# A change to a kernel

A Trainium2 kernel in Tile. Each change is traced through the code before it is run; then its result is given, and at the end why.

## The inputs

From the reference program:

~~~python
kernel_name = 'mk_xattn_ffn_d1_seqx_r4_12dc73'
~~~

The reference program's inputs, by name, type and shape:

~~~text
x: float32 [32, 128, 256]
ctx_768: float32 [32, 128, 192]
L0_xattn_Wq: float32 [256, 1024]
L0_xattn_Wk: float32 [192, 1024]
L0_xattn_Wv: float32 [192, 1024]
L0_xattn_Wo: float32 [1024, 256]
L0_xattn_bo: float32 [256]
L0_ffn_Wg: float32 [256, 8]
L0_ffn_bg: float32 [8]
L0_ffn_W1: float32 [8, 256, 1024]
L0_ffn_b1: float32 [8, 1024]
L0_ffn_W2: float32 [8, 1024, 256]
L0_ffn_b2: float32 [8, 256]
L0_ffn_gamma: float32 [256]
L0_ffn_beta: float32 [256]
~~~

## The kernel

This version passes the check below.

~~~python
import math
from contextlib import ExitStack
import concourse.bass as bass
import concourse.tile as tile
from concourse import mybir
from concourse.bass import ts
from concourse.masks import make_identity, make_upper_triangular
from concourse._compat import with_exitstack
F32 = mybir.dt.float32
AF = mybir.ActivationFunctionType
ALU = mybir.AluOpType
AX = mybir.AxisListType
PSUM = bass.MemoryType.PSUM
P = 128
HEADS = 16
DH = 64
NE = 8
LN_EPS = 1e-5
CAP = 4096
@with_exitstack
def kernel_body(
    ctx: ExitStack,
    tc: tile.TileContext,
    x: bass.AP,
    cx: bass.AP,
    wq: bass.AP,
    wk: bass.AP,
    wv: bass.AP,
    wo: bass.AP,
    bo: bass.AP,
    wg: bass.AP,
    bg: bass.AP,
    w1: bass.AP,
    b1: bass.AP,
    w2: bass.AP,
    b2: bass.AP,
    gamma: bass.AP,
    beta: bass.AP,
    out: bass.AP,
):
    nc = tc.nc
    NB, S, D = x.shape
    DC = cx.shape[2]
    INNER = wq.shape[1]
    HID = w1.shape[2]
    TB = 4
    NBLK = NB // TB
    TOK = TB * S
    KD = D // P
    CK = 96
    KC = DC // CK
    NHP = HEADS // 2
    NHC = HID // P
    HALF = INNER // 2
    NTOK = NB * S
    NFULL = (2 * NTOK - NE * 255 + 255) // 256
    NPART = (2 * NTOK - NFULL * 256) // P + NE - 1
    OLD = NBLK // 2
    EARLY = (2 * OLD * TOK - NE) // 256 + NE
    AHEAD = 6
    assert AHEAD <= (2 * OLD * TOK - NE * 255 + 255) // 256
    SLOTS = 12 * CAP
    const = ctx.enter_context(tc.tile_pool(name="const", bufs=1))
    keep = ctx.enter_context(tc.tile_pool(name="keep", bufs=1))
    ident = const.tile([P, P], F32, name="ident")
    make_identity(nc, ident)
    mhalf = const.tile([P, TB], F32, name="mhalf")
    nc.gpsimd.memset(mhalf, -0.5)
    euler = const.tile([P, TB], F32, name="euler")
    nc.gpsimd.memset(euler, math.e)
    rev = const.tile([P, NE], F32, name="rev")
    nc.gpsimd.iota(
        rev, pattern=[[-1, NE]], base=NE, channel_multiplier=0, allow_small_or_imprecise_dtypes=True
    )
    U32 = mybir.dt.int32
    lower = const.tile([P, P], F32, name="lower")
    make_upper_triangular(nc, lower, val=1.0, diag=False)
    ones = const.tile([P, P], F32, name="ones")
    nc.gpsimd.memset(ones, 1.0)
    ebase = const.tile([P, NE], F32, name="ebase")
    nc.gpsimd.iota(
        ebase, pattern=[[CAP, NE]], base=0, channel_multiplier=0, allow_small_or_imprecise_dtypes=True
    )
    tokid = const.tile([P, NB], U32, name="tokid")
    nc.gpsimd.iota(tokid, pattern=[[S, NB]], base=0, channel_multiplier=1)
    spare = const.tile([P, P, 2], U32, name="spare")
    nc.gpsimd.memset(spare, 0)
    nc.gpsimd.iota(spare[:, :, 0], pattern=[[1, P]], base=NTOK, channel_multiplier=0)
    zrow = const.tile([P, D], F32, name="zrow")
    nc.gpsimd.memset(zrow, 0.0)
    dram = ctx.enter_context(tc.tile_pool(name="dram", bufs=1, space=bass.MemoryType.DRAM))
    slots = dram.tile([SLOTS, 2], U32, name="slots")
    xrows = dram.tile([NTOK + P, D], F32, name="xrows")
    total = dram.tile([NTOK + P, D], F32, name="total")
    BW = NHC + D
    biases = dram.tile([NE, P, BW], F32, name="biases")
    def block(t, blk):
        return t[blk * TOK : (blk + 1) * TOK, :].rearrange("(t s) d -> s t d", s=S)
    DATA = mybir.DependencyInfo(mybir.DependencyClass.Sync, mybir.DependencyReason.DATA)
    placed, prefill = [], []
    def place_slots(at, info):
        s = nc.gpsimd.indirect_dma_start(
            out=slots, out_offset=bass.IndirectOffsetOnAxis(ap=at, axis=0), in_=info, in_offset=None
        )
        nc.gpsimd.memset(apart, 0.0)
        for p in placed:
            tc.declare_no_dep(s.ins, p.ins, reason="rows of their own")
        tc.add_manual_dep(s.ins, prefill[0].ins.name, DATA, reason="spare tokens first")
        placed.append(s)
    xres = [keep.tile([P, TB, D], F32, name=f"xres{i}", tag=f"xres{i}") for i in range(NBLK)]
    apart = keep.tile([1, 1], F32, name="apart")
    taken = keep.tile([P, NE], F32, name="taken")
    taken_old = keep.tile([P, NE], F32, name="taken_old")
    nc.gpsimd.memset(taken, 0.0)
    def tile_stats(pool, src, mv, t):
        st = pool.tile([P, 6], F32, name="bnst", tag="bnst")
        nc.vector.bn_stats(st, src[:, t, :])
        nc.vector.bn_aggr(mv[:, t, :], st)
    def deviation(pool, mv, rstd):
        ve = pool.tile([P, TB], F32, name="ve", tag="ve")
        nc.vector.tensor_scalar_add(ve, mv[:, :, 1], LN_EPS)
        nc.gpsimd.tensor_tensor(rstd, ve, mhalf, ALU.pow)
    def layer_stats(pool, src, mv, rstd):
        for t in range(TB):
            tile_stats(pool, src, mv, t)
        deviation(pool, mv, rstd)
    ET = mybir.EngineType
    aw = ctx.enter_context(tc.tile_pool(name="aw", bufs=1))
    a2 = ctx.enter_context(tc.tile_pool(name="a2", bufs=2))
    a4 = ctx.enter_context(tc.tile_pool(name="a4", bufs=4))
    sm = ctx.enter_context(tc.tile_pool(name="sm", bufs=2))
    tp = ctx.enter_context(tc.tile_pool(name="tp", bufs=1))
    f3 = ctx.enter_context(tc.tile_pool(name="f3", bufs=3))
    fs = ctx.enter_context(tc.tile_pool(name="fs", bufs=4))
    ps = ctx.enter_context(tc.tile_pool(name="ps", bufs=8, space=PSUM))
    def bank(name):
        return ps.tile([P, TB, P], F32, name=name, tag="bank")
    def flat(t):
        return t.rearrange("p t s -> p (t s)")
    NG = 2 * NE
    NRUN = NFULL + NPART
    WHO, ROWS, WEIGHTS = 6, 4, 2
    def steps(n, by, name, base=0):
        t = tp.tile([P, n], F32, name=name)
        nc.gpsimd.iota(
            t, pattern=[[by, n]], base=base, channel_multiplier=0, allow_small_or_imprecise_dtypes=True
        )
        return t
    upto = tp.tile([P, NG, NG], F32, name="upto")
    nc.gpsimd.memset(upto, 1.0)
    nc.gpsimd.affine_select(
        out=upto, in_=upto, pattern=[[1, NG], [-1, NG]], compare_op=ALU.is_ge, fill=0.0, base=0, channel_multiplier=0
    )
    region = tp.tile([P, 2, NE], F32, name="region")
    nc.gpsimd.iota(
        region, pattern=[[0, 2], [CAP, NE]], base=0, channel_multiplier=0, allow_small_or_imprecise_dtypes=True
    )
    starts = steps(CAP // 256, 256, "starts")
    by256 = steps(CAP // 256, 256, "by256", 256)
    by128 = steps(CAP // P, P, "by128")
    indices = steps(max(NFULL, NPART), 1, "indices")
    def at_rows(t, n, e):
        return t.unsqueeze(1).to_broadcast([P, n, e])
    def at_cols(t, n, e):
        return t.unsqueeze(2).to_broadcast([P, n, e])
    def new(n, name, size=None):
        return tp.tile([P, size or n], F32, name=name, tag=f"t_{name}")[:, :n]
    def pair(name):
        return tp.tile([P, 2, NE], F32, name=name, tag=f"t_{name}")
    def line(t):
        return t.rearrange("p c e -> p (c e)")
    def how_many(x, marks, op, name):
        n = marks.shape[1]
        hit = tp.tile([P, NE, n], F32, name=f"{name}_hit", tag=f"t_hit{n}")
        nc.vector.tensor_tensor(hit, at_cols(x, NE, n), at_rows(marks, NE, n), op)
        r = new(NE, name)
        nc.vector.tensor_reduce(r, hit, AX.X, ALU.add)
        return r
    def spans(x, g):
        m = tp.tile([P, g, g], F32, name="spans", tag=f"t_spans{g}")
        nc.vector.tensor_tensor(m, upto[:, :g, :g], at_rows(x, g, g), ALU.mult)
        ends = new(g, f"ends{g}")
        nc.vector.tensor_reduce(ends, m, AX.X, ALU.add)
        begins = new(g, f"begins{g}")
        nc.vector.tensor_tensor(begins, ends, x, ALU.subtract)
        return begins, ends
    def fill(rows, g, begins, ends, add, size):
        n = rows.shape[1]
        idx = indices[:, :n]
        over = tp.tile([P, n, g], F32, name="over", tag=f"t_over{n}")
        nc.vector.tensor_tensor(over, at_rows(ends, n, g), at_cols(idx, n, g), ALU.is_le)
        its = new(n, f"its{n}")
        nc.vector.tensor_reduce(its, over, AX.X, ALU.add)
        mine = tp.tile([P, n, g], F32, name="mine", tag=f"t_mine{n}")
        nc.vector.tensor_tensor(mine, at_rows(begins, n, g), at_cols(idx, n, g), ALU.is_le)
        nc.vector.tensor_tensor(mine, mine, over, ALU.subtract)
        nc.vector.tensor_tensor(mine, mine, at_rows(add, n, g), ALU.mult)
        base = new(n, f"base{n}")
        nc.vector.tensor_reduce(base, mine, AX.X, ALU.add)
        nc.vector.scalar_tensor_tensor(rows, idx, float(size), base, ALU.mult, ALU.add)
        return its
    def full_runs(count, old, table, used):
        n = table.shape[1]
        whole = how_many(count, by256, ALU.is_ge, "whole")
        each = pair("each")
        nc.vector.tensor_tensor(each[:, 0, :], old, whole, ALU.min)
        nc.vector.tensor_tensor(each[:, 0, :], each[:, 0, :], used, ALU.subtract)
        nc.vector.tensor_tensor(whole, whole, used, ALU.subtract)
        nc.vector.tensor_tensor(each[:, 1, :], whole, each[:, 0, :], ALU.subtract)
        begins, ends = spans(line(each), NG)
        add = pair("add")
        nc.vector.scalar_tensor_tensor(line(add), begins, -256.0, line(region), ALU.mult, ALU.add)
        nc.vector.scalar_tensor_tensor(add[:, 1, :], each[:, 0, :], 256.0, add[:, 1, :], ALU.mult, ALU.add)
        for c in range(2):
            nc.vector.scalar_tensor_tensor(add[:, c, :], used, 256.0, add[:, c, :], ALU.mult, ALU.add)
        yield
        its = fill(table[:, :, 0], NG, begins, ends, line(add), 256)
        second = new(n, f"second{n}")
        nc.vector.tensor_scalar(second, its, float(NE), -float(NE), ALU.is_ge, ALU.mult)
        nc.vector.tensor_tensor(table[:, :, 1], its, second, ALU.add)
        took = pair("took")
        nc.vector.tensor_scalar(line(took), begins, -1.0, float(n), ALU.mult, ALU.add)
        nc.vector.tensor_scalar_max(line(took), line(took), 0.0)
        nc.vector.tensor_tensor(line(took), line(took), line(each), ALU.min)
        now = new(NE, "used")
        nc.vector.tensor_tensor(now, took[:, 0, :], took[:, 1, :], ALU.add)
        nc.vector.tensor_tensor(now, now, used, ALU.add)
        yield
        return now
    def counted(parts):
        pc = flat(bank("pcount"))
        counts = pair("counts")
        for c, t in enumerate(parts):
            nc.tensor.matmul(pc[:, ts(c, NE)], lhsT=ones, rhs=t, start=True, stop=True)
        n = len(parts) * NE
        nc.vector.tensor_copy(line(counts)[:, :n], pc[:, :n])
        return counts
    tables = []
    def done(table):
        t = tp.tile([P, table.shape[1], 2], U32, name="tabi", tag=f"t_tabi{len(tables)}")
        nc.vector.tensor_copy(t, table)
        tables.append(t)
    NREST = NFULL - AHEAD
    order = [(0, i, 2) for i in range(AHEAD)]
    longs = [(1, i, 2) for i in range(EARLY - AHEAD)]
    shorts = [(1, NREST + i, 1) for i in range(NPART)]
    while shorts:
        order.append(shorts.pop(0))
        if len(shorts) > len(longs):
            order.append(shorts.pop(0))
        if longs:
            order.append(longs.pop(0))
    order += longs
    order += [(1, i, 2) for i in range(EARLY - AHEAD, NREST)]
    old = tp.tile([P, NE], F32, name="old")
    def first_runs(result):
        count = counted((taken_old,))[:, 0, :]
        nc.vector.tensor_copy(old, how_many(count, starts, ALU.is_gt, "old_now"))
        yield
        whole = how_many(count, by256, ALU.is_ge, "whole")
        begins, ends = spans(whole, NE)
        add = new(NE, "add128")
        nc.vector.scalar_tensor_tensor(add, begins, -256.0, ebase, ALU.mult, ALU.add)
        yield
        table = tp.tile([P, AHEAD, 2], F32, name="table0")
        its = fill(table[:, :, 0], NE, begins, ends, add, 256)
        yield
        nc.vector.tensor_copy(table[:, :, 1], its)
        used = new(NE, "now")
        nc.vector.tensor_scalar(used, begins, -1.0, float(AHEAD), ALU.mult, ALU.add)
        nc.vector.tensor_scalar_max(used, used, 0.0)
        nc.vector.tensor_tensor(used, used, whole, ALU.min)
        done(table)
        result.append(used)
        yield
    def all_runs(used):
        count = counted((taken,))[:, 0, :]
        table = tp.tile([P, NRUN - AHEAD, 2], F32, name="table1")
        used = yield from full_runs(count, old, table[:, :NREST, :], used)
        left = new(NE, "left")
        nc.vector.scalar_tensor_tensor(left, used, -256.0, count, ALU.mult, ALU.add)
        part = how_many(left, by128, ALU.is_gt, "part")
        begins, ends = spans(part, NE)
        add = new(NE, "add128")
        nc.vector.scalar_tensor_tensor(add, begins, -float(P), ebase, ALU.mult, ALU.add)
        nc.vector.scalar_tensor_tensor(add, used, 256.0, add, ALU.mult, ALU.add)
        rows = table[:, NREST:, :]
        its = fill(rows[:, :, 0], NE, begins, ends, add, P)
        none = new(NPART, "none")
        nc.vector.tensor_scalar(none, its, float(NE), float(NE * CAP), ALU.is_ge, ALU.mult)
        nc.vector.tensor_tensor(rows[:, :, 0], rows[:, :, 0], none, ALU.add)
        nc.vector.tensor_scalar_min(rows[:, :, 1], its, float(NE - 1))
        done(table)
        yield
    whos, weights, rows_of, turned, hiddens = {}, {}, {}, {}, {}
    def fetch_who(m):
        k, i, nt = order[m]
        row = nc.sync.value_load(tables[k][0:1, i, 0:1], min_val=0, max_val=SLOTS - 256)
        who = f3.tile([P, nt, 2], U32, name=f"who{m}", tag="who", bufs=10)
        got = nc.sync.dma_start(
            out=who, in_=slots[bass.ds(row, nt * P), :].rearrange("(t p) c -> p t c", p=P)
        )
        while placed:
            tc.add_manual_dep(got.ins, placed.pop().ins.name, DATA, reason="all slots are placed")
        whos[m] = who
    def fetch_weights(m):
        k, i, nt = order[m]
        e = nc.sync.value_load(tables[k][0:1, i, 1:2], min_val=0, max_val=NE - 1)
        if m % 3 == 1:
            w1t = a2.tile([P, KD, HID], F32, name=f"w1_{m}", tag="v")
            w2t = a2.tile([P, NHC, D], F32, name=f"w2_{m}", tag="v")
        else:
            both = a2.tile([P, 2, KD * HID], F32, name=f"w_{m}", tag="oT")
            w1t = both[:, 0, :].rearrange("p (k h) -> p k h", k=KD)
            w2t = both[:, 1, :].rearrange("p (c d) -> p c d", c=NHC)
        nc.sync.dma_start(out=w1t, in_=w1[bass.ds(e, 1)].rearrange("o (k p) h -> p (o k) h", p=P))
        bt = f3.tile([P, BW], F32, name=f"b_{m}", tag="b")
        nc.sync.dma_start(out=bt, in_=biases[bass.ds(e, 1)].rearrange("o p f -> (o p) f"))
        nc.sync.dma_start(out=w2t, in_=w2[bass.ds(e, 1)].rearrange("o (k p) d -> p (o k) d", p=P))
        weights[m] = w1t, bt, w2t
    def reach(rows, m):
        return rows[: OLD * TOK, :] if m < AHEAD else rows
    def fetch_rows(m):
        nt = order[m][2]
        if m < 2:
            if m == 0:
                rows_of["pair"] = a2.tile([P, 2, nt, D], F32, name="xg_pair", tag="xnT")
            xg = rows_of["pair"][:, m]
        else:
            xg = a4.tile([P, nt, D], F32, name=f"xg{m}", tag=("pr", "prT")[m % 2])
        for t in range(nt):
            nc.gpsimd.indirect_dma_start(
                out=xg[:, t, :],
                out_offset=None,
                in_=reach(xrows, m),
                in_offset=bass.IndirectOffsetOnAxis(ap=whos[m][:, t, 0:1], axis=0),
            )
        rows_of[m] = xg
    def turn(m):
        nt, xg = order[m][2], rows_of.pop(m)
        px = flat(bank("px"))
        for k in range(KD):
            for t in range(nt):
                j = k * nt + t
                nc.tensor.transpose(px[:, ts(j, P)], xg[:, t, ts(k, P)], ident)
        xT = a2.tile([P, KD, nt * P], F32, name=f"xT{m}", tag="kT")
        nc.vector.tensor_copy(xT.rearrange("p k s -> p (k s)"), px[:, : KD * nt * P])
        turned[m] = xT
    def hidden(m, then=None, at=0):
        nt, xT = order[m][2], turned.pop(m)
        w1t, bt, w2t = weights[m]
        tag, half = ("ctx", "cT")[m % 2], NHC // 2
        hT = [a2.tile([P, half, nt * P], F32, name=f"hT{m}_{i}", tag=tag) for i in range(2)]
        for c in range(NHC):
            ph = flat(bank("ph"))
            for k in range(KD):
                nc.tensor.matmul(
                    ph[:, : nt * P], lhsT=w1t[:, k, ts(c, P)], rhs=xT[:, k, :], start=(k == 0), stop=(k == KD - 1)
                )
            nc.scalar.activation(hT[c // half][:, c % half, :], ph[:, : nt * P], AF.Gelu, bias=bt[:, c : c + 1])
            if c == at and then is not None:
                then()
        hiddens[m] = hT
    added, early = [], []
    def outputs(m, then=None):
        nt, who, hT = order[m][2], whos.pop(m), hiddens.pop(m)
        mine = []
        w1t, bt, w2t = weights.pop(m)
        for t in range(nt):
            py = flat(bank("py"))
            for c in range(NHC):
                nc.tensor.matmul(
                    py[:, :D],
                    lhsT=hT[c // (NHC // 2)][:, c % (NHC // 2), ts(t, P)],
                    rhs=w2t[:, c, :],
                    start=(c == 0),
                    stop=(c == NHC - 1),
                )
            y = f3.tile([P, D], F32, name=f"y{m}_{t}", tag="y")
            nc.vector.tensor_tensor(y, py[:, :D], bt[:, NHC:], ALU.add)
            nc.vector.tensor_scalar(y, y, who[:, t, 1:2].bitcast(F32), None, ALU.mult)
            if t > 0:
                nc.gpsimd.memset(apart, 0.0)
            add = nc.gpsimd.indirect_dma_start(
                out=reach(total, m),
                out_offset=bass.IndirectOffsetOnAxis(ap=who[:, t, 0:1], axis=0),
                in_=y,
                in_offset=None,
                compute_op=ALU.add,
            )
            for other in mine:
                tc.declare_no_dep(add.ins, other.ins, reason="tokens of their own")
            for other in added:
                tc.add_manual_dep(add.ins, other.ins.name, DATA, reason="the run before")
            if m >= NRUN - 2:
                for other in early:
                    tc.declare_no_dep(add.ins, other.ins, reason="no tokens of the first blocks")
            mine.append(add)
            if t == 0 and then is not None:
                then()
        added[:] = mine
    NQ = NHP // 2
    KL = DC - P
    ctx.enter_context(tc.manual_schedule(engines={ET.PE, ET.DVE, ET.Activation, ET.Pool, ET.SP}))
    ctxs = {}
    def load_ctx(blk):
        t = a2.tile([P, TB, 2 * P], F32, name=f"ctx{blk}", tag="ctx")
        src = cx[ts(blk, TB)].rearrange("b s d -> s b d")
        nc.sync.dma_start(out=t[:, :, :DC], in_=src)
        nc.sync.dma_start(out=t[:, :, DC:], in_=src[:, :, P:])
        ctxs[blk] = t
    def load_x(blk):
        nc.sync.dma_start(out=xres[blk], in_=x[ts(blk, TB)].rearrange("b s d -> s b d"))
    wkm = aw.tile([P, INNER], F32, name="wkm")
    wkl = aw.tile([P, NQ, P], F32, name="wkl")
    wvm = aw.tile([P, INNER], F32, name="wvm")
    wvl = aw.tile([P, INNER], F32, name="wvl")
    wq_sb = aw.tile([P, KD, INNER], F32, name="wq_sb")
    wo_sb = aw.tile([P, NHP, D], F32, name="wo_sb")
    GW = P // TB
    wg_sb = aw.tile([P, KD, GW], F32, name="wg_sb")
    bo_sb = aw.tile([P, D], F32, name="bo_sb")
    bg_sb = aw.tile([P, NE], F32, name="bg_sb")
    first, second = slice(0, HALF), slice(HALF, INNER)
    wqr = wq.rearrange("(k p) i -> p k i", p=P)
    wkr = wk[P:, :].rearrange("p (q c i) -> c p q i", c=2, i=P)
    def load_wv(half, queue):
        for j in range(2):
            queue.dma_start(out=wvl[ts(j, KL), half], in_=wv[P:, half])
        queue.dma_start(out=wvm[:, half], in_=wv[:P, half])
    load_ctx(0)
    for j in range(2):
        nc.scalar.dma_start(out=wkl[ts(j, KL)], in_=wkr[j])
    nc.scalar.dma_start(out=wkm[:, first], in_=wk[:P, first])
    load_wv(first, nc.scalar)
    load_x(0)
    nc.sync.dma_start(out=wq_sb[:, :, first], in_=wqr[:, :, first])
    load_wv(second, nc.sync)
    nc.sync.dma_start(out=wkm[:, second], in_=wk[:P, second])
    nc.sync.dma_start(out=wq_sb[:, :, second], in_=wqr[:, :, second])
    load_x(1)
    load_ctx(1)
    nc.sync.dma_start(out=bo_sb, in_=bo.partition_broadcast(P))
    nc.sync.dma_start(out=wo_sb, in_=wo.rearrange("(k p) d -> p k d", p=P))
    nc.gpsimd.memset(wg_sb, 0.0)
    nc.sync.dma_start(out=wg_sb[:, :, :NE], in_=wg.rearrange("(k p) e -> p k e", p=P))
    nc.sync.dma_start(out=bg_sb, in_=bg.partition_broadcast(P))
    prefill.append(nc.sync.dma_start(
        out=slots.rearrange("(p r k) c -> p r k c", p=P, k=P),
        in_=spare.unsqueeze(1).to_broadcast([P, SLOTS // P // P, P, 2]),
    ))
    nc.sync.dma_start(out=xrows[NTOK:, :], in_=zrow)
    nc.sync.dma_start(out=total[NTOK:, :], in_=zrow)
    for blk in range(2, NBLK):
        load_x(blk)
    ball = a2.tile([P, NE, BW], F32, name="ball", tag="oT")
    brows = tp.tile([NE * NHC, P], F32, name="brows")
    nc.sync.dma_start(out=brows, in_=b1.rearrange("e (c p) -> (e c) p", p=P))
    nc.sync.dma_start(out=ball[:, :, NHC:], in_=b2.partition_broadcast(P))
    def biases_table():
        pb = flat(bank("pb"))
        nc.tensor.transpose(pb[:, : NE * NHC], brows, ident[: NE * NHC, : NE * NHC])
        nc.vector.tensor_copy(ball[:, :, :NHC], pb[:, : NE * NHC].rearrange("p (e c) -> p e c", c=NHC))
        nc.sync.dma_start(out=biases.rearrange("e p f -> p e f"), in_=ball)
    cTs, xnTs = {}, {}
    def turn_context(blk):
        c = ctxs.pop(blk)
        cT = a2.tile([P, 2, TOK], F32, name=f"cT{blk}", tag="cT")
        for k in range(2):
            pt = bank(f"ptc{k}")
            for t in range(TB):
                nc.tensor.transpose(pt[:, t, :], c[:, t, ts(k, P)], ident)
            if blk == 0:
                nc.vector.tensor_copy(cT[:, k, :], flat(pt))
            else:
                nc.scalar.copy(cT[:, k, :], flat(pt))
        cTs[blk] = cT
        if blk + 2 < NBLK:
            load_ctx(blk + 2)
    def normalise(src, mv, rstd, dst):
        for t in range(TB):
            nc.vector.tensor_scalar(
                dst[:, t, :], src[:, t, :], mv[:, t, 0:1], rstd[:, t : t + 1], ALU.subtract, ALU.mult
            )
    def turn_rows(rows, dst):
        for k in range(KD):
            pt = bank(f"ptx{k}")
            for t in range(TB):
                nc.tensor.transpose(pt[:, t, :], rows[:, t, ts(k, P)], ident)
            nc.vector.tensor_copy(dst[:, k, :], flat(pt))
    normed, stats = {}, {}
    def stats_x(blk):
        mv = sm.tile([P, TB, 2], F32, name=f"mv{blk}", tag="mv")
        rstd = sm.tile([P, TB], F32, name=f"rstd{blk}", tag="rstd")
        layer_stats(sm, xres[blk], mv, rstd)
        stats[blk] = mv, rstd
    def norm_x(blk):
        mv, rstd = stats.pop(blk)
        xn = a2.tile([P, TB, D], F32, name=f"xn{blk}", tag="rows")
        normalise(xres[blk], mv, rstd, xn)
        normed[blk] = xn
    def add_bias(blk):
        nc.vector.tensor_tensor(
            xres[blk], xres[blk], bo_sb.unsqueeze(1).to_broadcast([P, TB, D]), ALU.add
        )
    def turn_x(blk):
        xnT = a2.tile([P, KD, TOK], F32, name=f"xnT{blk}", tag="xnT")
        turn_rows(normed.pop(blk), xnT)
        xnTs[blk] = xnT
    pks, pvs, vals, kTs, qTs = {}, {}, {}, {}, {}
    def keys_rest(j):
        blk, q = divmod(j, NQ)
        pks[j] = [flat(bank(f"pk{c}")) for c in range(2)]
        for c in range(2):
            r = ts(c, KL)
            nc.tensor.matmul(pks[j][c], lhsT=wkl[r, q, :], rhs=cTs[blk][r, 1, :], start=True, stop=False)
    def keys(j):
        blk, q = divmod(j, NQ)
        kT = a2.tile([P, 2, TOK], F32, name=f"kT{j}", tag="kT")
        for c, pk in enumerate(pks.pop(j)):
            nc.tensor.matmul(
                pk, lhsT=wkm[:, ts(2 * q + c, P)], rhs=cTs[blk][:, 0, :], start=False, stop=True
            )
            nc.vector.tensor_copy(kT[:, c, :], pk)
        kTs[j] = kT
    def values_rest(blk, half, i):
        pvs[blk, half, i] = [flat(bank(f"pv{c}")) for c in range(2)]
        for c in range(2):
            r = ts(c, KL)
            nc.tensor.matmul(
                pvs[blk, half, i][c],
                lhsT=cTs[blk][r, 1, ts(2 * i + c, S)],
                rhs=wvl[r, ts(half, HALF)],
                start=True,
                stop=False,
            )
    def values(blk, half, i):
        if i == 0:
            vals[blk, half] = a2.tile([P, TB, HALF], F32, name=f"v{blk}_{half}", tag="v")
        for c, pv in enumerate(pvs.pop((blk, half, i))):
            t = 2 * i + c
            nc.tensor.matmul(
                pv, lhsT=cTs[blk][:, 0, ts(t, S)], rhs=wvm[:, ts(half, HALF)], start=False, stop=True
            )
            nc.scalar.copy(vals[blk, half][:, t, :], pv)
    def queries(j):
        blk, q = divmod(j, NQ)
        qT = a2.tile([P, 2, TOK], F32, name=f"qT{j}", tag="qT")
        for c in range(2):
            pq = flat(bank(f"pq{c}"))
            for k in range(KD):
                nc.tensor.matmul(
                    pq,
                    lhsT=wq_sb[:, k, ts(2 * q + c, P)],
                    rhs=xnTs[blk][:, k, :],
                    start=(k == 0),
                    stop=(k == KD - 1),
                )
            nc.scalar.activation(qT[:, c, :], pq, AF.Copy, scale=DH**-0.5)
        qTs[j] = qT
    raw, probs = {}, {}
    def attend(j):
        kT, qT = kTs.pop(j), qTs.pop(j)
        pss = []
        for c in range(2):
            pss += [bank(f"pss{c}{h}") for h in range(2)]
            for t in range(TB):
                for h in range(2):
                    nc.tensor.matmul(
                        pss[2 * c + h][:, t, :],
                        lhsT=qT[ts(h, DH), c, ts(t, S)],
                        rhs=kT[ts(h, DH), c, ts(t, S)],
                        start=True,
                        stop=True,
                    )
        raw[j] = []
        for h in range(4):
            nmax = sm.tile([P, TB], F32, name="nmax", tag="nmax", bufs=4)
            nc.vector.tensor_reduce(nmax, pss[h], AX.X, ALU.max, negate=True)
            pr = a4.tile([P, TB, S], F32, name="pr", tag="pr")
            den = sm.tile([P, TB], F32, name="den", tag="den", bufs=4)
            for t in range(TB):
                nc.scalar.activation(
                    pr[:, t, :],
                    pss[h][:, t, :],
                    AF.Exp,
                    bias=nmax[:, t : t + 1],
                    accum_out=den[:, t : t + 1],
                )
            raw[j].append((pr, den))
    def divide(j):
        probs[j] = []
        for pr, den in raw.pop(j):
            rden = sm.tile([P, TB], F32, name="rden", tag="rden", bufs=4)
            nc.vector.reciprocal(rden, den)
            nc.vector.tensor_tensor(pr, pr, rden.unsqueeze(2).to_broadcast([P, TB, S]), ALU.mult)
            probs[j].append(pr)
    prTs = {}
    def turn_probs(j):
        prTs[j] = []
        for h, pr in enumerate(probs.pop(j)):
            pt = bank(f"ptp{h}")
            for t in range(TB):
                nc.tensor.transpose(pt[:, t, :], pr[:, t, :], ident)
            prT = a4.tile([P, TB, S], F32, name="prT", tag="prT")
            if h % 2 == 0:
                nc.vector.tensor_copy(prT, pt)
            else:
                nc.scalar.copy(prT, pt)
            prTs[j].append(prT)
    oTs = {}
    def weigh(j):
        blk, q = divmod(j, NQ)
        if q == 0:
            oTs[blk] = a2.tile([P, NHP, TOK], F32, name=f"oT{blk}", tag="oT")
        v = vals[blk, q // (NQ // 2)]
        for c in range(2):
            po = bank(f"po{c}")
            c0 = ((2 * q + c) % (NHP // 2)) * P
            for t in range(TB):
                for h in range(2):
                    nc.tensor.matmul(
                        po[ts(h, DH), t, :],
                        lhsT=v[:, t, c0 + h * DH : c0 + (h + 1) * DH],
                        rhs=prTs[j][2 * c + h][:, t, :],
                        start=True,
                        stop=True,
                    )
            nc.vector.tensor_copy(oTs[blk][:, 2 * q + c, :], flat(po))
        prTs.pop(j)
    def project(blk, t):
        pw = flat(bank("pw"))
        for k in range(NHP):
            nc.tensor.matmul(
                pw[:, :D],
                lhsT=oTs[blk][:, k, ts(t, S)],
                rhs=wo_sb[:, k, :],
                start=(k == 0),
                stop=(k == NHP - 1),
            )
        nc.vector.tensor_tensor(xres[blk][:, t, :], pw[:, :D], xres[blk][:, t, :], ALU.add)
        if t == 0:
            stats[blk] = (
                sm.tile([P, TB, 2], F32, name=f"mv2_{blk}", tag="mv"),
                sm.tile([P, TB], F32, name=f"rstd2_{blk}", tag="rstd"),
            )
        mv, rstd = stats[blk]
        tile_stats(sm, xres[blk], mv, t)
        if t == TB - 1:
            deviation(sm, mv, rstd)
    gated = {}
    def norm_gate(blk):
        mv, rstd = stats.pop(blk)
        rows = a2.tile([P, TB, D], F32, name=f"rows{blk}", tag="rows")
        normalise(xres[blk], mv, rstd, rows)
        nc.sync.dma_start(out=block(xrows, blk), in_=rows)
        nc.sync.dma_start(out=block(total, blk), in_=rows)
        gated[blk] = rows
    def turn_gate(blk):
        xnT2 = aw.tile([P, KD, TOK], F32, name=f"xnT2_{blk}", tag="xnT2")
        turn_rows(gated.pop(blk), xnT2)
        gated[blk] = xnT2
    def gate(blk):
        xnT2 = gated.pop(blk)
        pg = flat(bank("pg"))
        for k in range(KD):
            for t in range(TB):
                nc.tensor.matmul(
                    pg[ts(t, GW), :P],
                    lhsT=wg_sb[:, k, :],
                    rhs=xnT2[:, k, ts(t, P)],
                    start=(k == 0),
                    stop=(k == KD - 1),
                )
        lgT = sm.tile([P, P], F32, name="lgT", tag="lgT", bufs=1)
        nc.vector.tensor_copy(lgT, pg[:, :P])
        gated[blk] = lgT, pg[:, P : 2 * P]
    def turn_logits(blk):
        lgT, pg = gated.pop(blk)
        nc.tensor.transpose(pg, lgT, ident)
        logits[blk] = pg.rearrange("p (t e) -> p t e", e=GW)
    logits = {}
    full = [P, TB, NE]
    def first_max(src, n):
        m = sm.tile([P, TB], F32, name=f"m{n}", tag=f"m{n}")
        nc.vector.tensor_reduce(m, src, AX.X, ALU.max)
        eq = sm.tile(full, F32, name=f"eq{n}", tag=f"eq{n}")
        nc.vector.tensor_tensor(eq, src, m.unsqueeze(2).to_broadcast(full), ALU.is_equal)
        nc.vector.tensor_tensor(eq, eq, rev.unsqueeze(1).to_broadcast(full), ALU.mult)
        r = sm.tile([P, TB], F32, name=f"r{n}", tag=f"r{n}")
        nc.vector.tensor_reduce(r, eq, AX.X, ALU.max)
        oh = sm.tile(full, F32, name=f"oh{n}", tag=f"oh{n}")
        nc.vector.tensor_tensor(oh, eq, r.unsqueeze(2).to_broadcast(full), ALU.is_equal)
        return m, oh
    def choose_first(blk):
        lg = sm.tile(full, F32, name="lg", tag="lg")
        nc.vector.tensor_tensor(
            lg, logits.pop(blk)[:, :, :NE], bg_sb.unsqueeze(1).to_broadcast(full), ALU.add
        )
        chosen[blk] = lg, *first_max(lg, 1)
    def choose_second(blk):
        lg, m1, oh1 = chosen[blk]
        lg2 = sm.tile(full, F32, name="lg2", tag="lg2")
        nc.vector.scalar_tensor_tensor(lg2, oh1, -3.0e38, lg, ALU.mult, ALU.add)
        m2, oh2 = first_max(lg2, 2)
        d = sm.tile([P, TB], F32, name="d", tag="d")
        nc.vector.tensor_tensor(d, m2, m1, ALU.subtract)
        ex = sm.tile([P, TB], F32, name="ex", tag="ex")
        nc.gpsimd.tensor_tensor(ex, euler, d, ALU.pow)
        chosen[blk] = oh1, oh2, ex
    def count_chosen(blk):
        oh1, oh2, ex = chosen[blk]
        mask = sm.tile(full, F32, name="mask", tag="mask")
        nc.vector.tensor_tensor(mask, oh1, oh2, ALU.add)
        before = sm.tile(full, F32, name="before", tag="before")
        nc.vector.tensor_copy(before[:, 0, :], taken)
        for t in range(1, TB):
            nc.vector.tensor_tensor(before[:, t, :], before[:, t - 1, :], mask[:, t - 1, :], ALU.add)
        nc.vector.tensor_tensor(taken, before[:, TB - 1, :], mask[:, TB - 1, :], ALU.add)
        if blk == OLD - 1:
            nc.vector.tensor_copy(taken_old, taken)
        chosen[blk] = oh1, oh2, ex, mask, before
    chosen, ranks = {}, {}
    def rank(blk):
        mask, before = chosen[blk][3:]
        pr = bank("prank")
        nc.tensor.matmul(pr[:, 0, : TB * NE], lhsT=lower, rhs=mask.rearrange("p t e -> p (t e)"), start=True, stop=False)
        nc.tensor.matmul(pr[:, 0, : TB * NE], lhsT=ones, rhs=before.rearrange("p t e -> p (t e)"), start=False, stop=True)
        ranks[blk] = pr[:, 0, : TB * NE].rearrange("p (t e) -> p t e", e=NE)
    def route(blk):
        oh1, oh2, ex = chosen.pop(blk)[:3]
        s1 = sm.tile([P, TB], F32, name="s1", tag="s1")
        nc.vector.tensor_scalar_add(s1, ex, 1.0)
        nc.vector.reciprocal(s1, s1)
        s2 = sm.tile([P, TB], F32, name="s2", tag="s2")
        nc.vector.tensor_tensor(s2, ex, s1, ALU.mult)
        place = sm.tile(full, F32, name="place", tag="place")
        nc.vector.tensor_tensor(place, ranks.pop(blk), ebase.unsqueeze(1).to_broadcast(full), ALU.add)
        at = sm.tile([P, 2, TB], F32, name="at", tag="at")
        info = sm.tile([P, 2, TB, 2], U32, name="info", tag="info")
        for c, (oh, s) in enumerate(((oh1, s1), (oh2, s2))):
            nc.vector.tensor_tensor(oh, oh, place, ALU.mult)
            nc.vector.tensor_reduce(at[:, c, :], oh, AX.X, ALU.add)
            nc.vector.tensor_copy(info[:, c, :, 0], tokid[:, ts(blk, TB)])
            nc.vector.tensor_copy(info[:, c, :, 1].bitcast(F32), s)
        ati = sm.tile([P, 2, TB], U32, name="ati", tag="ati")
        nc.vector.tensor_copy(ati, at)
        for t in range(TB):
            for c in range(2):
                place_slots(ati[:, c, t : t + 1], info[:, c, t, :])
    NSTEP = NBLK * NQ
    def share(j):
        blk, q = divmod(j, NQ)
        return (blk, 1, q) if q < 2 else (blk + 1, 0, q - 2)
    def has(j):
        return j < NSTEP and share(j)[0] < NBLK
    turn_context(0)
    keys_rest(0)
    values_rest(0, 0, 0)
    values_rest(0, 0, 1)
    stats_x(0)
    norm_x(0)
    keys(0)
    values(0, 0, 0)
    values(0, 0, 1)
    turn_x(0)
    queries(0)
    attend(0)
    add_bias(0)
    keys_rest(1)
    values_rest(*share(0))
    last = NBLK - 1
    first, used = [], []
    for j in range(NSTEP - 1):
        blk, q = divmod(j, NQ)
        past, more = blk > 0, blk < last
        keys(j + 1)
        if has(j):
            values(*share(j))
        divide(j)
        if q == 0:
            if blk > 1:
                route(blk - 2)
            if more:
                stats_x(blk + 1)
        if q == 1 and more:
            norm_x(blk + 1)
        if q == 2:
            if past:
                norm_gate(blk - 1)
            if more:
                add_bias(blk + 1)
        if q == 3 and past:
            choose_second(blk - 1)
        queries(j + 1)
        turn_probs(j)
        if q == 0 and more:
            turn_context(blk + 1)
        if q == 1 and more:
            turn_x(blk + 1)
        if q == 2 and past:
            turn_gate(blk - 1)
        if q == 3 and past:
            count_chosen(blk - 1)
        if j == 1:
            biases_table()
        if j == 5 * NQ:
            first = first_runs(used)
        if blk in (5, 6) and q < 2:
            next(first)
        if j == NSTEP - 6:
            for m in range(AHEAD):
                fetch_who(m)
        if j == NSTEP - 4:
            fetch_rows(0)
            fetch_rows(1)
        if q < 2 and past:
            project(blk - 1, 2 * q)
            project(blk - 1, 2 * q + 1)
        if j == NSTEP - 3:
            fetch_weights(0)
        if j == NSTEP - 2:
            turn(0)
        weigh(j)
        if q == 2 and past:
            gate(blk - 1)
        attend(j + 1)
        if q == 2 and past:
            turn_logits(blk - 1)
            choose_first(blk - 1)
        if q == 3 and past:
            rank(blk - 1)
        if j + 2 < NSTEP:
            keys_rest(j + 2)
        if has(j + 1):
            values_rest(*share(j + 1))
    j = NSTEP - 1
    choose_second(last - 1)
    divide(j)
    hidden(0)
    turn_probs(j)
    fetch_rows(2)
    count_chosen(last - 1)
    rank(last - 1)
    weigh(j)
    fetch_weights(1)
    gamma_sb = aw.tile([P, D], F32, name="gamma_sb", tag="bo_sb")
    nc.sync.dma_start(out=gamma_sb, in_=gamma.partition_broadcast(P))
    beta_sb = aw.tile([P, D], F32, name="beta_sb", tag="wkl")
    nc.sync.dma_start(out=beta_sb, in_=beta.partition_broadcast(P))
    route(last - 1)
    fetch_rows(3)
    project(last, 0)
    project(last, 1)
    turn(1)
    project(last, 2)
    project(last, 3)
    fetch_weights(2)
    norm_gate(last)
    fetch_rows(4)
    fetch_rows(5)
    hidden(1)
    turn(2)
    outputs(0, lambda: turn_gate(last))
    gate(last)
    fetch_weights(3)
    def logits_last():
        turn_logits(last)
        choose_first(last)
        choose_second(last)
        count_chosen(last)
    hidden(2, logits_last, 0)
    rank(last)
    turn(3)
    rest = all_runs(used.pop())
    route(last)
    next(rest)
    outputs(1, lambda: next(rest))
    fetch_weights(4)
    next(rest)
    for m in range(AHEAD, AHEAD + WHO):
        fetch_who(m)
    hidden(3)
    turn(4)
    outputs(2)
    fetch_weights(5)
    fetch_rows(6)
    fetch_rows(7)
    hidden(4)
    turn(5)
    outputs(3)
    fetch_weights(6)
    fetch_rows(8)
    fetch_rows(9)
    hidden(5)
    turn(6)
    outputs(4)
    fetch_weights(7)
    accs, scales, stored = {}, {}, {}
    ADDED = (OLD, OLD + 1)
    def of_block(t, blk):
        return t[ts(blk, TB)].rearrange("b s d -> s b d")
    def put_residual(blk):
        nc.vector.tensor_tensor(
            xres[blk], xres[blk], beta_sb.unsqueeze(1).to_broadcast([P, TB, D]), ALU.add
        )
        if blk in ADDED:
            stored[blk] = nc.sync.dma_start(out=of_block(out, blk), in_=xres[blk])
    def load_sums(blk, n=1):
        tag = ("qT", "xnT", "rows", "wkm", "wvm")[blk // 2 if blk < 6 else blk - 3]
        acc = (a2 if blk < 6 else aw).tile([P, TB, D], F32, name=f"acc{blk}", tag=tag)
        accs[blk] = acc
        loads = []
        for i in range(n):
            own = slice(blk * TOK + i * TOK // n, blk * TOK + (i + 1) * TOK // n)
            got = nc.sync.dma_start(
                out=acc[:, ts(i, TB // n), :], in_=total[own, :].rearrange("(t s) d -> s t d", s=S)
            )
            for other in added:
                tc.add_manual_dep(got.ins, other.ins.name, DATA, reason="these sums are complete")
            loads.append(got)
        return loads
    def measure(blk, tiles=range(TB)):
        if blk not in scales:
            scales[blk] = (
                fs.tile([P, TB, 2], F32, name="mv3", tag="mv3"),
                fs.tile([P, TB], F32, name="rstd3", tag="rstd3"),
            )
        mv, rstd = scales[blk]
        for t in tiles:
            tile_stats(fs, accs[blk], mv, t)
        if TB - 1 in tiles:
            deviation(fs, mv, rstd)
    def scale(blk):
        acc = accs[blk]
        mv, rstd = scales.pop(blk)
        shift = fs.tile([P, TB], F32, name="shift", tag="shift")
        nc.vector.scalar_tensor_tensor(shift, mv[:, :, 0], -1.0, rstd, ALU.mult, ALU.mult)
        for t in range(TB):
            nc.scalar.activation(
                acc[:, t, :], acc[:, t, :], AF.Identity, bias=shift[:, t : t + 1], scale=rstd[:, t : t + 1]
            )
    def multiply(blk, tiles=slice(0, TB)):
        piece = accs[blk][:, tiles, :]
        w = piece.shape[1]
        nc.vector.tensor_tensor(piece, piece, factors[0].unsqueeze(1).to_broadcast([P, w, D]), ALU.mult)
    def add_residual(blk, tiles=slice(0, TB)):
        piece = accs[blk][:, tiles, :]
        nc.vector.tensor_tensor(piece, piece, xres[blk][:, tiles, :], ALU.add)
    def store(blk, tiles=slice(0, TB)):
        nc.sync.dma_start(out=of_block(out, blk)[:, tiles, :], in_=accs[blk][:, tiles, :])
    def send(blk):
        add = nc.gpsimd.dma_start(out=of_block(out, blk), in_=accs.pop(blk), accum_op=ALU.add)
        tc.add_manual_dep(add.ins, stored[blk].ins.name, DATA, reason="the residual first")
    L = NRUN - 1
    pending = AHEAD - 1
    for m in range(AHEAD, L - 1):
        if m + WHO < NRUN:
            fetch_who(m + WHO)
        if m + ROWS < NRUN:
            fetch_rows(m + ROWS)
        if m + WEIGHTS < NRUN:
            fetch_weights(m + WEIGHTS)
        hidden(m)
        turn(m + 1)
        outputs(pending)
        pending = m
        if m - AHEAD - 4 in range(NBLK):
            put_residual(m - AHEAD - 4)
    turn(L)
    outputs(L - 2)
    for blk in range(OLD):
        early += load_sums(blk)
    hidden(L - 1)
    hidden(L)
    pf = flat(bank("factors"))
    nc.scalar.copy(pf[:, :D], gamma_sb)
    factors = [pf[:, :D]]
    measure(0)
    measure(1)
    scale(0)
    measure(2)
    scale(1)
    def third():
        measure(3)
        scale(2)
    def second():
        multiply(1)
        scale(3)
        multiply(2)
    outputs(L - 1, third)
    multiply(0)
    outputs(L, second)
    multiply(3)
    for blk in range(2):
        add_residual(blk)
        store(blk)
    for blk in range(OLD, NBLK):
        load_sums(blk, TB if blk == OLD else 1)
    for blk in range(2, OLD):
        add_residual(blk)
        store(blk)
    measure(OLD)
    measure(OLD + 1, range(2))
    for blk in range(OLD, NBLK - 1):
        scale(blk)
        measure(blk + 1, range(2, TB))
        if blk + 2 < NBLK:
            measure(blk + 2, range(2))
        multiply(blk)
        if blk in ADDED:
            send(blk)
    scale(last)
    add_residual(last - 1)
    store(last - 1)
    for h in range(2):
        tiles = slice(h * TB // 2, (h + 1) * TB // 2)
        multiply(last, tiles)
        add_residual(last, tiles)
        store(last, tiles)
_INS = [
    "x",
    "ctx_768",
    "L0_xattn_Wq",
    "L0_xattn_Wk",
    "L0_xattn_Wv",
    "L0_xattn_Wo",
    "L0_xattn_bo",
    "L0_ffn_Wg",
    "L0_ffn_bg",
    "L0_ffn_W1",
    "L0_ffn_b1",
    "L0_ffn_W2",
    "L0_ffn_b2",
    "L0_ffn_gamma",
    "L0_ffn_beta",
]
_OUTS = [((32, 128, 256), "float32")]
def kernel(**inputs):
    import numpy as _np
    import concourse.bacc as _bacc
    import concourse.tile as _tile
    from concourse import mybir as _mybir
    from concourse.bass_utils import run_bass_kernel_spmd as _run
    nc = _bacc.Bacc("TRN2", target_bir_lowering=False, num_devices=1)
    arrays, args = {}, []
    for name in _INS:
        a = _np.ascontiguousarray(inputs[name])
        arrays[f"in_{name}_dram"] = a
        args.append(nc.dram_tensor(f"in_{name}_dram", a.shape, _mybir.dt.from_np(a.dtype), kind="ExternalInput").ap())
    for i, (shape, dtype) in enumerate(_OUTS):
        dt = _mybir.dt.from_np(_np.dtype(dtype))
        args.append(nc.dram_tensor(f"out_{i}_dram", shape, dt, kind="ExternalOutput").ap())
    with _tile.TileContext(nc) as tc:
        kernel_body(tc, *args)
    r = _run(nc, [arrays], core_ids=[0])
    got = tuple(r.results[0][f"out_{i}_dram"] for i in range(len(_OUTS)))
    return got[0]
~~~

## The check

Each version is built for the chip and then run in the instruction-level simulator with its race detector on. The run must end, and the outputs must be finite and agree with the reference within bounds. A version can fail by a data race, a semaphore race, a deadlock, NaN or inf, wrong values, a read of memory that it has not written, or a refusal by the build. The simulator fills memory that was never written with NaN and refuses most reads of bytes that still belong to an earlier tile. Tile gives a tile its slot at its first write; tiles of one tag take their slots in the order in which the code first writes them, while other ready work may be reordered; a deadlock over slots is found when the kernel is built.

## Change 1, to the kernel above

~~~diff
--- before.py
+++ after.py
@@ -139,6 +139,7 @@
         return t.rearrange("p t s -> p (t s)")
     NG = 2 * NE
     NRUN = NFULL + NPART
+    SPARE = 3
     WHO, ROWS, WEIGHTS = 6, 4, 2
     def steps(n, by, name, base=0):
         t = tp.tile([P, n], F32, name=name)
@@ -243,7 +244,7 @@
     NREST = NFULL - AHEAD
     order = [(0, i, 2) for i in range(AHEAD)]
     longs = [(1, i, 2) for i in range(EARLY - AHEAD)]
-    shorts = [(1, NREST + i, 1) for i in range(NPART)]
+    shorts = [(1, NREST + i, 1) for i in range(NPART - SPARE)]
     while shorts:
         order.append(shorts.pop(0))
         if len(shorts) > len(longs):
@@ -252,6 +253,8 @@
             order.append(longs.pop(0))
     order += longs
     order += [(1, i, 2) for i in range(EARLY - AHEAD, NREST)]
+    MAIN = NRUN - SPARE
+    order += [(1, NREST + NPART - SPARE + i, 1) for i in range(SPARE)]
     old = tp.tile([P, NE], F32, name="old")
     def first_runs(result):
         count = counted((taken_old,))[:, 0, :]
@@ -392,7 +395,7 @@
                 tc.declare_no_dep(add.ins, other.ins, reason="tokens of their own")
             for other in added:
                 tc.add_manual_dep(add.ins, other.ins.name, DATA, reason="the run before")
-            if m >= NRUN - 2:
+            if MAIN - 2 <= m < MAIN:
                 for other in early:
                     tc.declare_no_dep(add.ins, other.ins, reason="no tokens of the first blocks")
             mine.append(add)
@@ -952,14 +955,14 @@
     def send(blk):
         add = nc.gpsimd.dma_start(out=of_block(out, blk), in_=accs.pop(blk), accum_op=ALU.add)
         tc.add_manual_dep(add.ins, stored[blk].ins.name, DATA, reason="the residual first")
-    L = NRUN - 1
+    L = MAIN - 1
     pending = AHEAD - 1
     for m in range(AHEAD, L - 1):
-        if m + WHO < NRUN:
+        if m + WHO < MAIN:
             fetch_who(m + WHO)
-        if m + ROWS < NRUN:
+        if m + ROWS < MAIN:
             fetch_rows(m + ROWS)
-        if m + WEIGHTS < NRUN:
+        if m + WEIGHTS < MAIN:
             fetch_weights(m + WEIGHTS)
         hidden(m)
         turn(m + 1)
@@ -967,6 +970,15 @@
         pending = m
         if m - AHEAD - 4 in range(NBLK):
             put_residual(m - AHEAD - 4)
+    spare_used = nc.values_load(tables[1][0:1, NREST + NPART - SPARE, 0:1], engines=[ET.PE, ET.DVE, ET.Activation, ET.Pool, ET.SP], min_val=0, max_val=SLOTS - 256)
+    with tc.If(spare_used < NE * CAP):
+        for m in range(MAIN, NRUN):
+            fetch_who(m)
+            fetch_rows(m)
+            fetch_weights(m)
+            turn(m)
+            hidden(m)
+            outputs(m)
     turn(L)
     outputs(L - 2)
     for blk in range(OLD):
~~~

### Trace

1. The hunks, in order.
 - `SPARE = 3` is a new constant.
 - `shorts` shrinks from NPART to `NPART - SPARE` entries.
 - `MAIN = NRUN - SPARE` is set, and three one-tile runs are appended to `order`.
 - The `declare_no_dep` window against `early` becomes `MAIN - 2 <= m < MAIN`.
 - `L = MAIN - 1`, and the loop's three prefetch bounds use MAIN.
 - After the loop, `nc.values_load` reads a `tables[1]` element on five engines. A `tc.If` then runs fetch_who, fetch_rows, fetch_weights, turn, hidden and outputs for m in MAIN..NRUN-1. The tags touched are who, pr/prT, v, oT, b, kT, ctx/cT, y and bank.

2. Shapes. NB = 32, S = 128 and D = 256 come from the output shape and TB = 4, so NBLK = 8, TOK = 512, NTOK = 4096, OLD = 4.
 - NFULL = (8192 - 2040 + 255)//256 = 25.
 - NPART = (8192 - 6400)//128 + 7 = 21, so NRUN = 46.
 - EARLY = 4088//256 + 8 = 23, and NREST = 19.
 - MAIN = 43 and L = 42.

3. Does `order` have 46 entries with the right tail? The first table gives 6, longs 17 and shorts 18, which makes 41. Then two late longs, i = 17 and 18, become m = 41 and 42. The appended rows are NREST+18..20, that is table rows 37..39, as m = 43..45. `table1` has NRUN - AHEAD = 40 rows, so they are in range. The window m = 41, 42 covers the same two late longs as before.

4. Does the guard test the right row? It reads `tables[1][0:1, 37, 0:1]`, the start row of the first spare run. Unused part runs get `NE * CAP` = 32768 added through `none`, and `its` does not decrease along the rows, so an unused row 37 implies unused rows 38 and 39. The condition `spare_used < NE * CAP` matches. The bound 49152 - 256 covers the value. The table was written by `done(table)` through `nc.vector.tensor_copy(t, table)` long before.

5. What is live when the If is reached? The loop runs m = 6..40. Its last trip, m = 40, executes `fetch_weights(42)` (42 < 43), `hidden(40)`, `turn(41)`, `outputs(39)`, and sets pending = 40. After the If come `turn(42)`, `outputs(40)`, `hidden(41)`, `hidden(42)`, `outputs(41)`, `outputs(42)`. At the If, therefore, runs 40, 41 and 42 all hold weights and biases, with outputs still to come.

6. kT, two slots: xT41 is live until `hidden(41)`. xT40 was freed by `hidden(40)`, so xT43 can take that slot. xT44 can take it again after `hidden(43)` if slots come from a free pool. By reuse inside the body, this tag alone need not stop anything.

7. who has ten slots: at the If whos 40, 41 and 42 are live, so the spares fit. Rows: xg42 sits in tag "pr" (42 % 2 = 0), while xg43 and xg45 use "prT" and xg44 uses "pr", four slots each. These fit. hT: hT40 holds both "ctx" slots until `outputs(40)`. hT43 (odd) uses the two "cT" slots, free since `outputs(39)`, but hT44 (even) needs "ctx", whose tiles hT44_0 and hT44_1 cannot be had while hT40 waits for the code after the If. That is already one blocked allocation.

8. b, three slots: `bt = f3.tile([P, BW], F32, name=f"b_{m}", tag="b")` from f3 with `bufs=3`. b_40 is read by `nc.vector.tensor_tensor(y, py[:, :D], bt[:, NHC:], ALU.add)` in `outputs(40)`, which is after the If. b_41 and b_42 are read later still. All three slots are taken when `fetch_weights(43)` writes b_43.

9. Does the loop itself not do the same? At trip m it also writes b_{m+2} while m-1, m and m+1 are live. There the load merely stalls the SP stream: PE and DVE each reach `outputs(m-1)` on their own, releasing b_{m-1}. Step 8 becomes a cycle only if the other engines cannot reach `outputs(40)` without the If finishing.

10. Can they? `tc.manual_schedule` names PE, DVE, Activation, Pool and SP, and the If schedules its body as a discrete unit that outside instructions cannot enter. DVE's work of `outputs(40)` follows the whole If on DVE. Inside the If, Activation's Gelu of `hidden(43)` needs b_43 (`bias=bt[:, c : c + 1]`), and DVE's add in `outputs(43)` needs b_43 and the matmuls over hT43. So b_43 waits for b_40, b_40 waits for `outputs(40)` on DVE, and that waits for the If body, which waits for b_43. The cycle closes.

11. The weights show the same independently. 43 % 3 = 1, so w1_43 and w2_43 use tag "v", two slots. 40 % 3 = 1 as well: w1_40 is free after `hidden(40)`, but w2_40 is held for `outputs(40)`. w1_43 takes one slot and w2_43 has none. For m = 44 (44 % 3 = 2), tag "oT" needs one of two slots, held by w_41 (41 % 3 = 2) and w_42 (42 % 3 = 0), both until after the If.

12. Does the condition being false at run time rescue it? No: slots are allocated while the body is built, whichever way the branch goes, and a slot deadlock is found at build.

13. Remaining places. `added` leaves the If holding the spare's add, so `outputs(40)` takes a manual dependency on an instruction inside the branch; the printed lines do not show how the builder treats that. Its ordering direction is forward, so it adds no cycle. The source of `values_load` is not printed either; nothing in its arguments is visibly illegal.

14. Weighing. The order table, the guard and the dependency window hold. The spare runs are placed while three ordinary runs are still in flight, and tags b, v, oT and ctx have no slot that can be freed before the If ends. The first to bite is b_43, on every schedule. The forecast is a slot deadlock found during the build.

Verdict before the run: it deadlocks (chance of passing: 4 in 100).

### Result

The version deadlocked.

~~~text
DeadlockException: Deadlock detected!
Tile w1_43_10590 (needed by I-10565, BassTileConditionalBlock from kernel.py::974) is waiting for a slot of tag 'v' of pool 'a2' (bufs=2); only 1 of that tag's slots is held (by w2_40_10320), but this control-flow block can't start until as many are free as its body uses.
If the tiles on a line above must be live at the same time, raise bufs= for their tag or give some of them another tag.
  line 1066, in kernel: with _tile.TileContext(nc) as tc:
~~~

## Trying a fix

Step 11 found it: w1_43 needs tag 'v' of a2, bufs=2, while w2_40 holds one slot until `outputs(L - 2)` after the block. Steps 7 and 8 name the same slip for ctx and b. The block has to begin after run 40, before runs 41 and 42 take slots it needs.

~~~diff
--- before.py
+++ after.py
@@ -963,12 +963,14 @@
         if m + ROWS < MAIN:
             fetch_rows(m + ROWS)
-        if m + WEIGHTS < MAIN:
+        if m + WEIGHTS < L - 1:
             fetch_weights(m + WEIGHTS)
         hidden(m)
-        turn(m + 1)
+        if m + 1 < L - 1:
+            turn(m + 1)
         outputs(pending)
         pending = m
         if m - AHEAD - 4 in range(NBLK):
             put_residual(m - AHEAD - 4)
+    outputs(L - 2)
     spare_used = nc.values_load(tables[1][0:1, NREST + NPART - SPARE, 0:1], engines=[ET.PE, ET.DVE, ET.Activation, ET.Pool, ET.SP], min_val=0, max_val=SLOTS - 256)
     with tc.If(spare_used < NE * CAP):
@@ -980,6 +982,8 @@
             hidden(m)
             outputs(m)
+    fetch_weights(L - 1)
+    fetch_weights(L)
+    turn(L - 1)
     turn(L)
-    outputs(L - 2)
     for blk in range(OLD):
         early += load_sums(blk)
~~~

At the block v, oT, b, kT, ctx, cT and bank now have no holder waiting for later code. Only who41, who42, xg41 and xg42 stay live, in tags of ten and four slots, beside at most three who tiles, two prT and one pr. The early loads still follow the spare adds. The remaining risk is the manual dependencies that cross the branch through `added`, whose handling is not printed; a second fault there is possible. Chance of passing: 66 in 100.

The patched version passed the check.

The patch writes `outputs` of run 40 before the block and the weight loads of runs 41 and 42 behind it, and in that order the build finds no slot deadlock. The run does not show which way the branch went, nor any hunk alone, and it was not on a chip. The patch cures the fault. Those loads and `turn(L - 1)` now stand behind run 40 and the block in the code, whichever way the branch goes. The try's "has to begin" is too strong, since the message also offers more `bufs=` or other tags. Separate tags for the spare runs' weights and biases would not be enough alone: hT44 also needs "ctx", and hT40 holds both of its slots until `outputs(40)`.

## Why change 1 failed

The deciding rule comes from the message: the control-flow block "can't start until as many are free as its body uses". Where `tc.manual_schedule` holds a tile's last reader behind the block, the tile can never free its slot for it.

In the passing kernel the same `fetch_weights` lines stood outside any conditional block. A load that lacked a slot held up the SP stream, while the other engines could go on to the `outputs` that frees the slot.

On a chip. The build stops while the instructions are being ordered, so no program exists and nothing reaches a chip.

The trace in hindsight. The forecast was right. Step 5 decided it: runs 40 to 42 still hold tiles at the If; step 11 found the reported tag.

Step 11's "w1_43 takes one slot" is false: w1_43 is the tile named as waiting, because the whole block cannot start. Step 14's "The first to bite is b_43, on every schedule" is false: the message names w1_43, which `fetch_weights` also writes before b_43. Step 14 also counts "v" among the tags with no slot that can be freed before the If ends, which is false: `hidden(40)` frees the slot of w1_40, and the message reports only one "v" slot held. Step 6 judged "kT" by reuse inside the body, not by the block's start; whether "kT" alone would block was not run.

The waits named on "b", "oT" and "ctx" cannot arise in the patched version, where no tile of those tags is held across the block. Step 13's doubts on `values_load` and on dependencies out of the branch close as far as the check goes: the patched version keeps both.

To carry over. When work is moved into a `tc.If`, count per tag the slots its body uses against tiles already written whose last reader stands after the block. By this message the block waits for the slots before it starts, so a load that merely stalled in straight-line code can deadlock there.
